# Mix stage: layer-norm apply moved to the Scalar engine, attention-sum scaling moved to GpSimd, pipeline slots rearranged

A Trainium2 kernel in raw Bass, reviewed for correctness before it was run.

## The reference

~~~python
import numpy as np
import jax
import jax.numpy as jnp
def _softmax(x, axis=-1):
    return jax.nn.softmax(x, axis=axis)
def _gelu(x):
    return jax.nn.gelu(x, approximate=True)
def _silu(x):
    return jax.nn.silu(x)
def _sigmoid(x):
    return jax.nn.sigmoid(x)
def _layernorm(x, axis=-1, eps=1e-05):
    m = jnp.mean(x, axis=axis, keepdims=True)
    v = jnp.var(x, axis=axis, keepdims=True)
    return (x - m) / jnp.sqrt(v + eps)
def _scatter_add(tgt, idx, src, axis=0):
    return tgt.at[idx].add(src)
def _segment_sum(src, seg, n):
    return jax.ops.segment_sum(src, seg, n)
kernel_name = 'mk_seq_preln_d2_jaxref_r4_8c9ef9'
def setup_inputs(seed: int=0):
    np.random.seed(seed)
    _w = jnp.asarray
    def _L0_attn_setup():
        import jax, jax.numpy as jnp
        import numpy as np
        B, L, D, H = (2, 512, 256, 16)
        Dh = D // H
        key = jax.random.key(seed)
        kx, kq, kk, kv, ko = jax.random.split(key, 5)
        scale = 1.0 / np.sqrt(D)
        return {'x': jax.random.normal(kx, (B, L, D), dtype=jnp.float32), 'Wq': jax.random.normal(kq, (D, H, Dh), dtype=jnp.float32) * scale, 'Wk': jax.random.normal(kk, (D, H, Dh), dtype=jnp.float32) * scale, 'Wv': jax.random.normal(kv, (D, H, Dh), dtype=jnp.float32) * scale, 'Wout': jax.random.normal(ko, (H, Dh, D), dtype=jnp.float32) * (1.0 / np.sqrt(D))}
    _L0_attn_in = _L0_attn_setup()
    def _L0_ffn_setup():
        import jax, jax.numpy as jnp
        import numpy as np
        B, S, D, O, E, K = (4, 512, 256, 256, 8, 2)
        key = jax.random.key(seed)
        ks = jax.random.split(key, 5)
        scale_in = 1.0 / np.sqrt(D)
        x = jax.random.normal(ks[0], (B, S, D), dtype=jnp.float32)
        gate_w = jax.random.uniform(ks[1], (E, D), jnp.float32, -scale_in, scale_in)
        gate_b = jax.random.uniform(ks[2], (E,), jnp.float32, -scale_in, scale_in)
        expert_w = jax.random.uniform(ks[3], (E, D, O), jnp.float32, -scale_in, scale_in)
        expert_b = jax.random.uniform(ks[4], (E, O), jnp.float32, -scale_in, scale_in)
        return {'x': x, 'gate_w': gate_w, 'gate_b': gate_b, 'expert_w': expert_w, 'expert_b': expert_b}
    _L0_ffn_in = _L0_ffn_setup()
    def _L1_attn_setup():
        import jax, jax.numpy as jnp
        import numpy as np
        EMBED_DIM = 256
        NUM_HEADS = 16
        HEAD_DIM = EMBED_DIM // NUM_HEADS
        NUM_LANDMARKS = 64
        REG = 1e-06
        BATCH = 2
        SEQ = 2048
        def _sq_dists(X, L):
            Xn = jnp.sum(X * X, axis=-1, keepdims=True)
            Ln = jnp.sum(L * L, axis=-1, keepdims=True)
            XL = jnp.einsum('bhnd,bhkd->bhnk', X, L)
            return jnp.maximum(Xn + jnp.swapaxes(Ln, -2, -1) - 2.0 * XL, 0.0)
        key = jax.random.key(seed)
        ks = jax.random.split(key, 10)
        s = 0.02
        inp = {'query': jax.random.normal(ks[0], (BATCH, SEQ, EMBED_DIM), dtype=jnp.float32), 'Wq': jax.random.normal(ks[1], (EMBED_DIM, EMBED_DIM), dtype=jnp.float32) * s, 'bq': jnp.zeros((EMBED_DIM,), jnp.float32), 'Wk': jax.random.normal(ks[2], (EMBED_DIM, EMBED_DIM), dtype=jnp.float32) * s, 'bk': jnp.zeros((EMBED_DIM,), jnp.float32), 'Wv': jax.random.normal(ks[3], (EMBED_DIM, EMBED_DIM), dtype=jnp.float32) * s, 'bv': jnp.zeros((EMBED_DIM,), jnp.float32), 'Wo': jax.random.normal(ks[4], (EMBED_DIM, EMBED_DIM), dtype=jnp.float32) * s, 'bo': jnp.zeros((EMBED_DIM,), jnp.float32), 'temperature': jnp.asarray(float(HEAD_DIM), jnp.float32), 'landmark_idx': jnp.arange(NUM_LANDMARKS, dtype=jnp.int32) * (SEQ // NUM_LANDMARKS)}
        return inp
    _L1_attn_in = _L1_attn_setup()
    def _L1_ffn_setup():
        import jax, jax.numpy as jnp
        import numpy as np
        key = jax.random.key(seed)
        kx, kw = jax.random.split(key)
        x = jax.random.normal(kx, (32, 1024, 256), dtype=jnp.float32)
        weight = jax.random.normal(kw, (256, 256), dtype=jnp.float32) * 0.01
        return {'x': x, 'weight': weight}
    _L1_ffn_in = _L1_ffn_setup()
    _d = {'L0_attn_x': _L0_attn_in['x'], 'L0_attn_Wq': _L0_attn_in['Wq'], 'L0_attn_Wk': _L0_attn_in['Wk'], 'L0_attn_Wv': _L0_attn_in['Wv'], 'L0_attn_Wout': _L0_attn_in['Wout'], 'L0_ffn_gate_w': _L0_ffn_in['gate_w'], 'L0_ffn_gate_b': _L0_ffn_in['gate_b'], 'L0_ffn_expert_w': _L0_ffn_in['expert_w'], 'L0_ffn_expert_b': _L0_ffn_in['expert_b'], 'L1_attn_Wq': _L1_attn_in['Wq'], 'L1_attn_bq': _L1_attn_in['bq'], 'L1_attn_Wk': _L1_attn_in['Wk'], 'L1_attn_bk': _L1_attn_in['bk'], 'L1_attn_Wv': _L1_attn_in['Wv'], 'L1_attn_bv': _L1_attn_in['bv'], 'L1_attn_Wo': _L1_attn_in['Wo'], 'L1_attn_bo': _L1_attn_in['bo'], 'L1_attn_temperature': _L1_attn_in['temperature'], 'L1_attn_landmark_idx': _L1_attn_in['landmark_idx'], 'L1_ffn_weight': _L1_ffn_in['weight']}
    _x0 = _d['L0_attn_x']
    _d['L0_attn_x'] = jax.random.normal(jax.random.fold_in(jax.random.key(seed), 1), (1, 4096, 256), dtype=_x0.dtype)
    del _x0
    return _d
def reference(L0_attn_x, L0_attn_Wq, L0_attn_Wk, L0_attn_Wv, L0_attn_Wout, L0_ffn_gate_w, L0_ffn_gate_b, L0_ffn_expert_w, L0_ffn_expert_b, L1_attn_Wq, L1_attn_bq, L1_attn_Wk, L1_attn_bk, L1_attn_Wv, L1_attn_bv, L1_attn_Wo, L1_attn_bo, L1_attn_temperature, L1_attn_landmark_idx, L1_ffn_weight):
    def _L0_attn_ref(x, Wq, Wk, Wv, Wout):
        import jax, jax.numpy as jnp
        import numpy as np
        B, L, D, H = (2, 512, 256, 16)
        Dh = D // H
        q = jnp.einsum('bld,dhe->blhe', x, Wq)
        k = jnp.einsum('bld,dhe->blhe', x, Wk)
        v = jnp.einsum('bld,dhe->blhe', x, Wv)
        a = jnp.einsum('bqhd,bkhd->bhqk', q, k) / Dh ** 0.5
        Lq = x.shape[1]
        mask = jnp.tril(jnp.ones((1, 1, Lq, Lq), dtype=jnp.bool_))
        NEG_INF = jnp.finfo(jnp.float32).min
        a = jnp.where(mask, a, NEG_INF)
        a = jax.nn.softmax(a, axis=-1)
        o = jnp.einsum('bhqk,bkhd->bqhd', a, v)
        return jnp.einsum('blhe,hed->bld', o, Wout)
    def _L0_ffn_ref(x, gate_w, gate_b, expert_w, expert_b):
        import jax, jax.numpy as jnp
        import numpy as np
        B, S, D, O, E, K = (4, 512, 256, 256, 8, 2)
        logits = jnp.einsum('bsd,ed->bse', x, gate_w) + gate_b
        if K < E:
            topv, topi = jax.lax.top_k(logits, K)
            keep = jax.nn.one_hot(topi, E, dtype=jnp.float32).sum(axis=-2)
            logits = jnp.where(keep > 0, logits, -jnp.inf)
        gate_score = jax.nn.softmax(logits, axis=-1)
        expert_out = jnp.einsum('bsd,edo->bseo', x, expert_w) + expert_b
        out = jnp.einsum('bseo,bse->bso', expert_out, gate_score)
        return out
    def _L1_attn_ref(query, Wq, bq, Wk, bk, Wv, bv, Wo, bo, temperature, landmark_idx):
        import jax, jax.numpy as jnp
        import numpy as np
        EMBED_DIM = 256
        NUM_HEADS = 16
        HEAD_DIM = EMBED_DIM // NUM_HEADS
        NUM_LANDMARKS = 64
        REG = 1e-06
        BATCH = 2
        SEQ = 2048
        def _sq_dists(X, L):
            Xn = jnp.sum(X * X, axis=-1, keepdims=True)
            Ln = jnp.sum(L * L, axis=-1, keepdims=True)
            XL = jnp.einsum('bhnd,bhkd->bhnk', X, L)
            return jnp.maximum(Xn + jnp.swapaxes(Ln, -2, -1) - 2.0 * XL, 0.0)
        b, n, _ = query.shape
        Q = (query @ Wq.T + bq).reshape(b, n, NUM_HEADS, HEAD_DIM).transpose(0, 2, 1, 3)
        K = (query @ Wk.T + bk).reshape(b, n, NUM_HEADS, HEAD_DIM).transpose(0, 2, 1, 3)
        V = (query @ Wv.T + bv).reshape(b, n, NUM_HEADS, HEAD_DIM).transpose(0, 2, 1, 3)
        landmarks = K[:, :, landmark_idx, :]
        C_Q = _sq_dists(Q, landmarks)
        C_K = _sq_dists(K, landmarks)
        W_sq = C_K[:, :, landmark_idx, :]
        Phi_Q = jnp.exp(-C_Q / temperature)
        Phi_K = jnp.exp(-C_K / temperature)
        W_kernel = jnp.exp(-W_sq / temperature) + REG * jnp.eye(NUM_LANDMARKS, dtype=query.dtype)
        Z = jnp.einsum('bhnk,bhnd->bhkd', Phi_K, V)
        Y = jnp.linalg.solve(W_kernel, Z)
        out_unnorm = jnp.einsum('bhnk,bhkd->bhnd', Phi_Q, Y)
        Phi_K_sum = jnp.sum(Phi_K, axis=-2)[..., None]
        norm = jnp.einsum('bhnk,bhko->bhno', Phi_Q, jnp.linalg.solve(W_kernel, Phi_K_sum))
        norm = jnp.maximum(norm, 1e-10)
        out = out_unnorm / norm
        out = out.transpose(0, 2, 1, 3).reshape(b, n, EMBED_DIM)
        return out @ Wo.T + bo
    def _L1_ffn_ref(x, weight):
        import jax, jax.numpy as jnp
        import numpy as np
        b_weight = jnp.sign(weight)
        return jnp.einsum('bsi,oi->bso', x, b_weight)
    x = L0_attn_x
    x = x + _L0_attn_ref(_layernorm(x, axis=-1), L0_attn_Wq, L0_attn_Wk, L0_attn_Wv, L0_attn_Wout)
    x = x + _L0_ffn_ref(_layernorm(x, axis=-1), L0_ffn_gate_w, L0_ffn_gate_b, L0_ffn_expert_w, L0_ffn_expert_b)
    x = x + _L1_attn_ref(_layernorm(x, axis=-1), L1_attn_Wq, L1_attn_bq, L1_attn_Wk, L1_attn_bk, L1_attn_Wv, L1_attn_bv, L1_attn_Wo, L1_attn_bo, L1_attn_temperature, L1_attn_landmark_idx)
    x = x + _L1_ffn_ref(_layernorm(x, axis=-1), L1_ffn_weight)
    return x
_drawn_inputs = setup_inputs
def setup_inputs(seed=0):
    import zlib
    import numpy as np
    out = dict(_drawn_inputs(seed))
    spreads = {'L1_attn_bq': (0.0, 0.8),
     'L1_attn_bk': (0.0, 0.8),
     'L1_attn_bv': (0.0, 0.285),
     'L1_attn_bo': (0.0, 0.1)}
    factors = {'L1_attn_Wq': 8.0, 'L1_attn_Wk': 8.0, 'L1_attn_Wv': 8.0}
    for name, (base, spread) in spreads.items():
        noise = np.random.default_rng([zlib.crc32(name.encode()), seed]).standard_normal(out[name].shape)
        drawn = base * np.exp(spread * noise) if base else spread * noise
        out[name] = jnp.asarray(drawn.astype(out[name].dtype))
    for name, factor in factors.items():
        out[name] = (out[name] * factor).astype(out[name].dtype)
    return out
~~~

## The kernel before

This version passed the check below.

Parts that the change does not touch are left out, as marked.

~~~python
from contextlib import ExitStack
import concourse.bass as bass
from concourse import mybir
F32 = mybir.dt.float32
BF16 = mybir.dt.bfloat16
I32 = mybir.dt.int32
ALU = mybir.AluOpType
ACT = mybir.ActivationFunctionType
AX = mybir.AxisListType.X
P = 128
N = 4096
D = 256
DC = D // P
H = 16
DH = D // H
T = 512
NT = N // T
SUB = T // P
G = 4
NG = H // G
E = 8
TOP = 2
M = 64
PAIRS = H // 2
LN_EPS = 1e-5
REG = 1e-6
NORM_MIN = 1e-10
MASKED = -3.0e38
def stage_sems(ctx, nc, stage, names):
    return {n: ctx.enter_context(nc.semaphore(f"{stage}_{n}")) for n in names}
# ... lines 31 to 36 left out
LOOP_SEMS = 54
# ... lines 38 to 48 left out
def bc(ap, axis, shape):
    return ap.unsqueeze(axis).broadcast_to(shape)
def ln_stats(dve, ch, x, st, mv, s_var):
    for s in range(SUB):
        ch.step(dve.bn_stats(st[:, s, :], x[:, s, :]))
    ch.wait()
    for s in range(SUB):
        dve.bn_aggr(mv[:, s, :], st[:, s, :]).then_inc(s_var, 1)
def ln_rstd(pool, ch, mv, rstd, neghalf, s_var, n_var, s_rstd):
    pool.wait_ge(s_var, n_var)
    ch.link(pool.tensor_scalar(rstd[:, :], mv[:, :, 1], LN_EPS, None, ALU.add))
    pool.tensor_tensor(rstd[:, :], rstd[:, :], neghalf[:, 0:SUB], ALU.pow).then_inc(s_rstd, 1)
def ln_apply(dve, x, xn, mv, rstd, s_rstd, n_rstd, s_xn):
    dve.wait_ge(s_rstd, n_rstd)
    for s in range(SUB):
        dve.tensor_scalar(xn[:, s, :], x[:, s, :], mv[:, s, 0:1], rstd[:, s:s + 1],
                          ALU.subtract, ALU.mult).then_inc(s_xn, 1)
def transpose_tile(pe, ps, bank, xn, ident, s_xn, n_xn, s_ps):
    for s in range(SUB):
        pe.wait_ge(s_xn, n_xn + s + 1)
        for c in range(DC):
            last = pe.transpose(ps[:, bank + c, s * P:(s + 1) * P], xn[:, s, c * P:(c + 1) * P], ident[:, :])
    last.then_inc(s_ps, 1)
def setup(nc, io, k, ps):
    names = ["w_in", "sgn_in", "gate_in", "small_in", "pool", "dve", "id_ok", "tr_ps", "tr_sb", "sgn"]
    with ExitStack() as ctx:
        sem = stage_sems(ctx, nc, "setup", names)
        raw = ctx.enter_context(nc.sbuf_tensor("raw", [P, 5, DC, D], F32))
        sgn = ctx.enter_context(nc.sbuf_tensor("sgn", [P, DC, D], F32))
        neg = ctx.enter_context(nc.sbuf_tensor("neg", [P, DC, D], F32))
        graw = ctx.enter_context(nc.sbuf_tensor("graw", [E, D], F32))
        zeros = ctx.enter_context(nc.sbuf_tensor("zeros", [P, 8, P], F32))
        idx = ctx.enter_context(nc.sbuf_tensor("idx", [P, M], I32))
        under = ctx.enter_context(nc.sbuf_tensor("under", [P, M], F32))
        m8 = ctx.enter_context(nc.sbuf_tensor("m8", [P, 8], F32))
        i8 = ctx.enter_context(nc.sbuf_tensor("i8", [P, 8, 8], F32))
        weights = [("L1_attn_Wq", k.wq1), ("L1_attn_Wk", k.wk1), ("L1_attn_Wv", k.wv1), ("L1_attn_Wo", k.wo1),
                   ("L1_ffn_weight", k.wf)]
        with nc.Block() as block:
# ... lines 88 to 164 left out
            def _(dve):
# ... lines 166 to 169 left out
                ch.wait()
                dve.tensor_tensor(sgn[:], sgn[:], neg[:], ALU.subtract).then_inc(sem["sgn"], 1)
                for i, (_, dst) in enumerate(weights):
                    dve.wait_ge(sem["tr_ps"], i + 1)
# ... lines 174 to 189 left out
def project(nc, io, k, ps, scr):
    XP, QP, VP = 0, 2, 6
    names = ["x_in", "dve", "pool", "var", "rstd", "xn", "xt_ps", "xt", "qk_ps", "v_ps", "p1", "rest", "p2", "p3", "v", "out"]
    with ExitStack() as ctx:
        sb = lambda n, shape, dt=F32: ctx.enter_context(nc.sbuf_tensor(n, shape, dt))
# ... lines 195 to 217 left out
        def step(i, start, products):
            with nc.Block() as block:
                @block.sync
                def _(sp):
                    if start:
                        sp.dma_start(x[:], io["L0_attn_x"].rearrange("o (i s p) d -> (o i) p s d", s=SUB, p=P)[i + 1]).then_inc(sem["x_in"], 16)
                    if products:
                        for a, dst in ((0, scr.q), (1, scr.k)):
                            for n, made in enumerate(("p1", "p2", "p3")):
                                sp.wait_ge(sem[made], 2 * (a + 1))
                                sp.dma_start(dst.rearrange("a (c p) (i n) -> i a p c n", c=DC, n=T)[i, n],
                                             part[:, a, n]).then_inc(sem["out"], 16)
                        sp.wait_ge(sem["v"], 1)
                        sp.dma_start(scr.v.rearrange("(i s p) n -> i p s n", s=SUB, p=P)[i],
# ... lines 232 to 234 left out
                def _(dve):
                    ch = Chain(dve, sem["dve"])
                    def remainder(o):
                        a, c = o // DC, o % DC
                        dve.wait_ge(sem["p1"], o + 1)
                        dve.scalar_tensor_tensor(out=rest[:, o, :], in0=ps[:, QP + o, :], scalar=scale[a], in1=part[:, a, 0, c, :],
                                                 op0=ALU.mult, op1=ALU.subtract).then_inc(sem["rest"], 1)
                    if products:
                        remainder(0)
# ... lines 244 to 254 left out
                def _(pool):
                    ch = Chain(pool, sem["pool"])
                    for o in range(4):
                        if products:
                            a, c = o // DC, o % DC
                            pool.wait_ge(sem["p2"], o + 1)
                            pool.tensor_tensor(part[:, a, 2, c, :], rest[:, o, :], part[:, a, 1, c, :], ALU.subtract).then_inc(sem["p3"], 1)
                        if start and o == 1:
                            ln_rstd(pool, ch, mv, rstd, k.neghalf, sem["var"], SUB, sem["rstd"])
# ... lines 264 to 280 left out
                def _(act):
                    def second(o):
                        a, c = o // DC, o % DC
                        act.wait_ge(sem["rest"], o + 1)
                        act.activation(part[:, a, 1, c, :], rest[:, o, :], ACT.Copy).then_inc(sem["p2"], 1)
                    if products:
                        for o in range(4):
                            a, c = o // DC, o % DC
                            act.wait_ge(sem["qk_ps"], o + 1)
                            act.activation(part[:, a, 0, c, :], ps[:, QP + o, :], ACT.Copy, scale=scale[a]).then_inc(sem["p1"], 1)
                            if o:
                                second(o - 1)
# ... lines 293 to 304 left out
TILES = [7, 0, 2, 6, 3, 1, 5, 4]
QSLOTS = 8
KROWS = 6 * DH
SROWS = KROWS + 2
QPARTS = (0, 0, 1, 1, 0, 2)
KPARTS = (0, 1, 0, 1, 2, 0)
MAXSLOTS = 3
OSLOTS = 4
AHEAD = 4
LEAD = 1
def tile(n):
    return TILES[n % len(TILES)]
def attend_schedule(first, end):
    HOP, ROWS_IN, LOAD, COPY = 0.15, 2.5, 2.5, 0.6
# ... lines 319 to 387 left out
def attend(nc, io, k, ps, scr):
    NTL = len(TILES)
# ... lines 390 to 392 left out
    LT = max(TILES[:LEAD]) + 1
    def off(n, c):
        return max(0, c - SUB * TILES[n]) * P
    names = [f"k_in{i}" for i in range(NT)] + [f"v_in{i}" for i in range(NT)] + [f"q_in{n}" for n in range(NTL)] + \
            [f"rows_in{n}" for n in range(NTL)] + [f"stored{n}" for n in range(NTL)] + \
            ["lead_in", "scores", "probs", "summed", "max_ps", "max_used", "neg_max", "turned", "out_sb", "dve", "ones"]
    with ExitStack() as ctx:
        sb = lambda n, shape, dt=F32: ctx.enter_context(nc.sbuf_tensor(n, shape, dt))
# ... lines 401 to 413 left out
        AV, RING = 4, 5
        def group(g, steps, first, end):
# ... lines 416 to 418 left out
            with nc.Block() as block:
# ... lines 420 to 566 left out
                def _(dve):
                    ch = Chain(dve, sem["dve"])
                    for i, u in enumerate(ring):
# ... lines 570 to 573 left out
                        if u[0] == "m":
# ... lines 575 to 578 left out
                            if (s, b, j) == (SUB - 1, t, G - 1):
# ... lines 580 to 585 left out
                                dve.scalar_tensor_tensor(out=cb[:, n % 2, :, :, 1], in0=nms, scalar=-1.0, in1=cb[:, n % 2, :, :, 0],
                                                         op0=ALU.mult, op1=ALU.subtract).then_inc(sem["neg_max"], 1)
                                dve.wait_ge(sem["neg_max"], n - first + 1)
                        else:
# ... lines 590 to 593 left out
                            dve.engine_nop().then_inc(sem["max_used"], 1)
                @block.gpsimd
                def _(pool):
                    if not whole:
                        pool.memset(kb[KROWS:SROWS, :, :], 1.0).then_inc(sem["ones"], 1)
                        pool.wait_ge(sem["ones"], 1)
            nc.all_engine_barrier(sems_to_clear=cleared(sem))
        lead_only = [st for st in attend_schedule(LEAD, NTL + LEAD) if st[0] in "mt" and st[1] >= NTL]
        group(-1, lead_only, NTL, NTL + LEAD)
        with nc.Fori(0, NG - 1) as g:
            group(g, attend_schedule(LEAD, NTL + LEAD), LEAD, NTL + LEAD)
        group(NG - 1, attend_schedule(LEAD, NTL), LEAD, NTL)
FINISH_NORM, FINISH_APPLY, START_SCALE, START_ADD, START_APPLY, START_GATE, START_PICK, START_BIAS = 0, 1, 2, 4, 6, 9, 11, 13
def mix(nc, io, k, ps, scr):
    XP, TP, EP, LP = 0, 2, 4, 7
    EBANKS = 3
    UNITS = SUB * E // 2
    names = ["x_in", "o_in", "den_in", "dve", "pool", "on", "o_ps", "var", "rstd", "xn", "tn_ps", "tn", "gl_ps", "expo",
             "expd", "gate", "gt_ps", "gt", "bias_ps", "e_ps", "e_used", "now", "x1_now", "gate_now", "f_var", "f_rstd", "f_xn",
             "f_ps", "f_out", "hot", "l_ps"]
    with ExitStack() as ctx:
        sb = lambda n, shape, dt=F32: ctx.enter_context(nc.sbuf_tensor(n, shape, dt))
        wsem = stage_sems(ctx, nc, "mixw", ["in_", "zero", "lrow", "lt_ps", "lt", "den", "inv", "stored"])
        sem = loop_sems(k.loop_sems, names)
        wout, we, eb = sb("w_out", [P, DC, D]), sb("w_e", [P, DC, E, D]), sb("e_bias", [E, D])
        o, den = sb("o_c", [P, DC, T]), sb("den_c", [P, DC, T])
        x = sb("x_c", [P, SUB, D])
        x1, xt, gate = sb("x1_c", [P, SUB, D]), sb("xt_c", [P, DC, T]), sb("gate", [P, SUB, E])
        x1n, xtn, gaten = sb("x1_next", [P, SUB, D]), sb("xt_next", [P, DC, T]), sb("gate_next", [P, SUB, E])
        xn, fn = sb("xn_c", [P, SUB, D]), sb("fn_c", [P, SUB, D])
        st, mv, rstd = sb("st_c", [P, SUB, 6]), sb("mv_c", [P, SUB, 2]), sb("rstd_c", [P, SUB])
        fst, fmv, frstd = sb("fst_c", [P, SUB, 6]), sb("fmv_c", [P, SUB, 2]), sb("frstd_c", [P, SUB])
        lg, gm, gs = sb("lg", [P, SUB, E]), sb("gm", [P, SUB]), sb("gs", [P, SUB])
        more, ties = sb("more", [P, SUB, E, E]), sb("ties", [P, SUB, E, E])
        rank, ex = sb("rank", [P, SUB, E]), sb("ex", [P, SUB, E])
        gt = sb("gt", [E, T])
        hot, tok = sb("hot", [P, SUB, M]), k.tok
        lx = sb("lx", [M, D])
        inv = sb("inv_den", [P, T])
        with nc.Block() as block:
            @block.sync
            def _(sp):
                for i in range(NT):
                    sp.dma_start(inv[i * H:(i + 1) * H, :], scr.o.rearrange("(h r) n -> r h n", h=H)[DH][:, i * T:(i + 1) * T])\
                      .then_inc(wsem["den"], 16)
                sp.dma_start(wout[:], io["L0_attn_Wout"].rearrange("(c h) e n -> (h e) c n", c=DC)).then_inc(wsem["in_"], 16)
                for e in range(E):
# ... lines 641 to 647 left out
            def _(dve):
                dve.wait_ge(wsem["den"], 16 * NT)
                dve.reciprocal(inv[:], inv[:]).then_inc(wsem["inv"], 1)
                dve.memset(hot[:], 0.0).then_inc(wsem["zero"], 1)
            @block.tensor
            def _(pe):
                pe.wait_ge(wsem["zero"], 1)
                pe.matmul(ps[0:M, LP, 0:D], hot[:, 0, :], hot[:].rearrange("p s m -> p (s m)"), start=True, stop=True).then_inc(wsem["lrow"], 1)
                pe.wait_ge(wsem["lrow"], 1)
        def half(ap, bank, s):
            return ap[:, bank + s // 2, (s % 2) * D:(s % 2 + 1) * D]
        def step(i, start, experts, finish):
            with nc.Block() as block:
                @block.sync
                def _(sp):
                    if start:
                        ov = scr.o.rearrange("(c h two e) (i n) -> i two c h e n", c=DC, two=2, e=DH, n=T)
                        rv = scr.r.rearrange("i (c h) n -> i c h n", c=DC)
                        for c in range(DC):
                            sp.dma_start(den[:, c], bc(rv[i + 1, c], 1, [H // DC, DH, T])).then_inc(sem["den_in"], 16)
                            sp.dma_start(o[:, c], ov[i + 1, 0, c]).then_inc(sem["o_in"], 16)
                        sp.dma_start(x[:], io["L0_attn_x"].rearrange("o (i s p) d -> (o i) p s d", s=SUB, p=P)[i + 1]).then_inc(sem["x_in"], 16)
                @block.tensor
                def _(pe):
                    def project_out():
                        pe.wait_ge(sem["on"], 1)
                        for s in range(SUB):
                            for c in range(DC):
                                mm = pe.matmul(half(ps, XP, s), o[:, c, s * P:(s + 1) * P], wout[:, c, :], start=(c == 0), stop=(c == DC - 1))
                            mm.then_inc(sem["o_ps"], 1)
                    def gate_logits():
                        pe.wait_ge(sem["tn"], 1)
                        for s in range(SUB):
                            for c in range(DC):
                                mm = pe.matmul(ps[:, XP, s * E:(s + 1) * E], xtn[:, c, s * P:(s + 1) * P], k.gate_w[:, c, :],
                                               start=(c == 0), stop=(c == DC - 1))
                        mm.then_inc(sem["gl_ps"], 1)
                    def gate_rows():
                        pe.wait_ge(sem["gate"], 1)
                        for s in range(SUB):
# ... lines 688 to 694 left out
                    def landmark_rows():
                        pe.wait_ge(sem["hot"], 1)
                        for s in range(SUB):
                            mm = pe.matmul(ps[0:M, LP, 0:D], hot[:, s, :], fn[:, s, :], start=False, stop=True, skip_group_check=True)
                        mm.then_inc(sem["l_ps"], 1)
                    for n in range(UNITS):
                        if experts:
                            s, e = n // (E // 2), 2 * (n % (E // 2))
                            if n % (E // 2) == 0:
                                pe.wait_ge(sem["now"], s + 1)
                            if n >= EBANKS:
                                pe.wait_ge(sem["e_used"], n - EBANKS + 1)
                            for c in range(DC):
                                mm = pe.matmul(ps[:, EP + n % EBANKS, :], xt[:, c, s * P:(s + 1) * P],
                                               we[:, c, e:e + 2, :].rearrange("p e n -> p (e n)"), start=(c == 0), stop=(c == DC - 1))
                            mm.then_inc(sem["e_ps"], 1)
                        if finish and n == FINISH_APPLY + 2:
                            transpose_tile(pe, ps, TP, fn, k.ident, sem["f_xn"], 0, sem["f_ps"])
                            landmark_rows()
                        if start and n == START_SCALE + 1:
                            project_out()
                        if start and n == START_APPLY + 1:
                            if finish:
                                pe.wait_ge(sem["f_out"], 1)
                            transpose_tile(pe, ps, TP, xn, k.ident, sem["xn"], 0, sem["tn_ps"])
                        if start and n == START_APPLY + 2:
                            gate_logits()
                        if start and n == START_PICK + 1:
                            gate_rows()
                        if start and n == START_PICK + 2:
                            gated_biases()
                @block.vector
                def _(dve):
                    ch = Chain(dve, sem["dve"])
                    def gate_ranks():
                        full = [P, SUB, E, E]
                        dve.wait_ge(sem["gl_ps"], 1)
                        ch.link(dve.tensor_tensor(lg[:], ps[:, XP, 0:SUB * E].rearrange("p (s e) -> p s e", s=SUB),
                                                  bc(k.gate_b[:, :], 1, [P, SUB, E]), ALU.add))
                        ch.step(dve.tensor_reduce(gm[:], lg[:], AX, ALU.max))
                        ch.step(dve.tensor_tensor(more[:], bc(lg[:], 2, full), bc(lg[:], 3, full), ALU.is_gt))
                        ch.step(dve.tensor_tensor(ties[:], bc(lg[:], 2, full), bc(lg[:], 3, full), ALU.is_equal))
                        ch.wait()
                        dve.tensor_tensor(lg[:], lg[:], bc(gm[:], 2, [P, SUB, E]), ALU.subtract).then_inc(sem["expd"], 1)
                        ch.link(dve.tensor_tensor(ties[:], ties[:], bc(k.before[:], 1, full), ALU.mult))
                        ch.step(dve.tensor_tensor(more[:], more[:], ties[:], ALU.add))
                    def gate_weights():
# ... lines 742 to 746 left out
                        ch.link(dve.reciprocal(gs[:], gs[:]))
                        dve.tensor_tensor(gaten[:], gaten[:], bc(gs[:], 2, [P, SUB, E]), ALU.mult).then_inc(sem["gate"], 1)
                    if experts:
                        dve.tensor_copy(gate[:], gaten[:]).then_inc(sem["gate_now"], 1)
                    for n in range(UNITS):
                        if experts:
# ... lines 753 to 760 left out
                                                             in1=(x1n if n == 0 else x1)[:, s, :], op0=ALU.mult, op1=ALU.add))
                            to = k.x2[:, bass.ds(i * SUB + s, 1), :].rearrange("p o d -> p (o d)") if e == E - 2 else x1[:, s, :]
                            dve.scalar_tensor_tensor(out=to, in0=bank[:, D:2 * D], scalar=gate[:, s, e + 1:e + 2],
                                                     in1=x1[:, s, :], op0=ALU.mult, op1=ALU.add).then_inc(sem["e_used"], 1)
                            if not e == E - 2:
                                dve.wait_ge(sem["e_used"], n + 1)
                        if finish and n == FINISH_NORM:
                            for s in range(SUB):
                                ch.step(dve.bn_stats(fst[:, s, :], k.x2[:, bass.ds((i - 1) * SUB + s, 1), :].rearrange("p o d -> p (o d)")))
                            ch.wait()
                            for s in range(SUB):
                                dve.bn_aggr(fmv[:, s, :], fst[:, s, :]).then_inc(sem["f_var"], 1)
                            ch.link(dve.tensor_tensor(hot[:], bc(k.idx[:, :], 1, [P, SUB, M]), bc(tok[:], 2, [P, SUB, M]), ALU.is_equal))
                            dve.tensor_scalar(tok[:], tok[:], float(T), None, ALU.add).then_inc(sem["hot"], 1)
                        if finish and n == FINISH_APPLY:
                            dve.wait_ge(sem["f_rstd"], 1)
                            for s in range(SUB):
                                dve.tensor_scalar(fn[:, s, :], k.x2[:, bass.ds((i - 1) * SUB + s, 1), :].rearrange("p o d -> p (o d)"),
                                                  fmv[:, s, 0:1], frstd[:, s:s + 1], ALU.subtract, ALU.mult).then_inc(sem["f_xn"], 1)
                        if start and n == START_SCALE:
                            dve.wait_ge(sem["den_in"], 32)
                            dve.wait_ge(sem["o_in"], 32)
                            dve.tensor_tensor(o[:], o[:], den[:], ALU.mult).then_inc(sem["on"], 1)
                        if start and n == START_ADD:
                            dve.wait_ge(sem["x_in"], 16)
                            if experts:
                                dve.wait_ge(sem["x1_now"], 1)
                            for s in range(SUB):
                                dve.wait_ge(sem["o_ps"], 2 * (s // 2) + 2)
                                ch.step(dve.tensor_tensor(x1n[:, s, :], x[:, s, :], half(ps, XP, s), ALU.add))
                            ch.wait()
                            ln_stats(dve, ch, x1n, st, mv, sem["var"])
                        if start and n == START_APPLY:
                            ln_apply(dve, x1n, xn, mv, rstd, sem["rstd"], 1, sem["xn"])
                        if start and n == START_GATE:
                            gate_ranks()
                        if start and n == START_PICK:
                            gate_weights()
                        if start and n == START_BIAS:
                            dve.wait_ge(sem["bias_ps"], 1)
                            for s in range(SUB):
                                ch.step(dve.tensor_tensor(x1n[:, s, :], x1n[:, s, :], half(ps, XP, s), ALU.add))
                @block.gpsimd
                def _(pool):
                    ch = Chain(pool, sem["pool"])
                    if experts:
                        pool.tensor_copy(x1[:, 1:], x1n[:, 1:]).then_inc(sem["x1_now"], 1)
                    if finish:
                        ln_rstd(pool, ch, fmv, frstd, k.neghalf, sem["f_var"], SUB, sem["f_rstd"])
                    if start:
                        ln_rstd(pool, ch, mv, rstd, k.neghalf, sem["var"], SUB, sem["rstd"])
                @block.scalar
                def _(act):
                    if experts:
                        for s in range(SUB):
                            act.activation(xt[:, :, s * P:(s + 1) * P], xtn[:, :, s * P:(s + 1) * P], ACT.Copy).then_inc(sem["now"], 1)
                    if finish:
                        act.wait_ge(sem["f_ps"], 1)
                        act.activation(k.xn3t[:, :, bass.ds((i - 1) * T, T)], ps[:, TP:TP + DC, :], ACT.Copy).then_inc(sem["f_out"], 1)
                    if start:
                        act.wait_ge(sem["tn_ps"], 1)
                        if experts:
                            act.wait_ge(sem["now"], SUB)
                        act.activation(xtn[:], ps[:, TP:TP + DC, :], ACT.Copy).then_inc(sem["tn"], 1)
                        act.wait_ge(sem["expd"], 1)
                        act.activation(ex[:], lg[:], ACT.Exp).then_inc(sem["expo"], 1)
                        act.wait_ge(sem["gt_ps"], 1)
                        act.activation(gt[:], ps[0:E, XP + 1, :], ACT.Copy).then_inc(sem["gt"], 1)
            nc.all_engine_barrier(sems_to_clear=cleared(sem))
        step(-1, start=True, experts=False, finish=False)
        step(0, start=True, experts=True, finish=False)
        with nc.Fori(1, NT - 1) as i:
            step(i, start=True, experts=True, finish=True)
# ... lines 834 to 847 left out
NROW, OROW = 64, 96
LROWS = OROW + 1
def landmark_operands(nc, io, k, ps, la, lk, scr):
    with ExitStack() as ctx:
        sb = lambda n, shape, dt=F32: ctx.enter_context(nc.sbuf_tensor(n, shape, dt))
# ... lines 853 to 856 left out
        with nc.Block() as block:
            @block.tensor
            def _(pe):
                for c in range(DC):
                    for ic in range(DC):
                        mm = pe.matmul(ps[:, 0, c * M:(c + 1) * M], k.wk1[:, ic, c * P:(c + 1) * P], k.lxt[:, ic, :],
                                       start=(ic == 0), stop=(ic == DC - 1))
                mm.then_inc(sem["l_ps"], 1)
                pe.wait_ge(sem["sq"], 2)
                pe.matmul(ps[NROW:NROW + 32, 1, 0:G * M], k.sel[:, :], sql[:].rearrange("p g m -> p (g m)"), start=True, stop=True,
# ... lines 867 to 877 left out
            def _(dve):
                ch = Chain(dve, sem["dve"])
                ch.step(dve.memset(lk[OROW:LROWS], 1.0))
                for g in range(G):
                    ch.step(dve.tensor_copy(la[NROW:NROW + 32, g], k.blk1[NROW:NROW + 32]))
                dve.wait_ge(sem["l_ps"], 1)
                for g in range(G):
                    r, c = 64 * (g % 2), g // 2
                    ch.step(dve.tensor_scalar(lk[0:64, g, :], ps[r:r + 64, 0, c * M:(c + 1) * M], k.bk1[r:r + 64, c:c + 1], None, ALU.add))
                ch.wait()
                for g in range(G):
                    ch.step(dve.tensor_tensor(la[0:64, g], bc(lk[0:64, g, :], 1, [64, G, M]), k.blk2[:], ALU.mult))
                dve.tensor_tensor(sql[:], lk[0:64], lk[0:64], ALU.mult).then_inc(sem["sq"], 1)
                ch.wait()
                dve.tensor_tensor(sq[:], laf[0:64], laf[0:64], ALU.mult).then_inc(sem["sq"], 1)
                dve.wait_ge(sem["n_ps"], 2)
                ch.step(dve.tensor_copy(lk[NROW:NROW + 32], ps[NROW:NROW + 32, 1, 0:G * M].rearrange("p (g m) -> p g m", g=G)))
                ch.link(dve.tensor_copy(laf[OROW:LROWS].rearrange("p (b g) m -> p b (g m)", b=2), ps[OROW:LROWS, 2:4, :]))
                dve.engine_nop().then_inc(sem["ready"], 1)
                dve.wait_ge(sem["w_ps"], 1)
                dve.tensor_scalar(wm[:].rearrange("p (b h) m -> p b (h m)", b=2), ps[0:M, 4:6, :], 0.0, None, ALU.max).then_inc(sem["w"], 1)
                dve.wait_ge(sem["w"], 2)
                dve.tensor_tensor(wm[:], wm[:], bc(k.regi[:], 1, [M, H, M]), ALU.add).then_inc(sem["w"], 1)
            @block.scalar
            def _(act):
                act.wait_ge(sem["w"], 1)
                act.activation(wm[:], wm[:], ACT.Exp, scale=k.negt[0:M, 0:1]).then_inc(sem["w"], 1)
            @block.sync
            def _(sp):
# ... lines 907 to 922 left out
def operand_act(act, ps, a, b, sq, sem, PB, NB):
    for g in range(G):
        r, c = 64 * (g % 2), g // 2
        act.wait_ge(sem["a_ps"], c + 1)
        act.activation(a[0:64, g, :], ps[r:r + 64, PB + c, :], ACT.Identity, bias=b[r:r + 64, c:c + 1]).then_inc(sem["a_in"], 1)
    act.wait_ge(sem["a_in"], G)
    act.activation(sq[:], a[0:64], ACT.Square).then_inc(sem["sq"], 1)
# ... lines 930 to 932 left out
OPERAND = ["a_ps", "a_in", "sq", "an_ps", "an_in"]
KEY_STEPS = (("D0",), ("D1",), ("K0",), ("Z0", "D2"), ("D3",), ("Z1",), ("K1", "Z2"), ("V", "Z3", "N"))
def keys(nc, io, k, ps, scr, winv, zt, acc):
    KP, PV, CP, ZP = 0, 1, 2, 6
    SWEEPS = M // NT
    with ExitStack() as ctx:
        sb = lambda n, shape, dt=F32: ctx.enter_context(nc.sbuf_tensor(n, shape, dt))
# ... lines 940 to 969 left out
        def step(i, start, features):
            with nc.Block() as block:
# ... lines 972 to 1026 left out
                def _(dve):
                    ch = Chain(dve, sem["dve"])
                    def sweep(p):
# ... lines 1030 to 1038 left out
                        ch.link(dve.tensor_tensor(u[:], bc(sc[:], 2, [P, 8, M]), bc(col[:], 1, [P, 8, M]), ALU.mult))
                        dve.tensor_tensor(w[:], w[:], u[:], ALU.subtract).then_inc(sem["swept"], 1)
                        dve.wait_ge(sem["swept"], p + 1)
                    if features:
                        dve.tensor_copy(spread[:], k.spread[:, bass.ds(i, 1), :].rearrange("p o n -> p (o n)")).then_inc(sem["spread"], 1)
                    for p in range(SWEEPS):
                        if features:
# ... lines 1046 to 1053 left out
                def _(act):
                    def shift(c):
# ... lines 1056 to 1058 left out
                        for h in range(2):
                            act.activation(a[0:64, 2 * c + h, :], ps[64 * h:64 * h + 64, KP, :], ACT.Identity,
                                           bias=k.bk1[64 * h:64 * h + 64, c:c + 1]).then_inc(sem["a_in"], 1)
                    for s in range(SUB + 1):
                        if features:
# ... lines 1064 to 1071 left out
                            if s > 0:
                                act.wait_ge(sem["clamp"], s)
                                if s > 2:
                                    act.wait_ge(sem["z_ps"], s - 2)
                                    act.wait_ge(sem["acc"], s - 2)
                                act.activation(phi[:, (s - 1) % 2], cl[:, (s - 1) % 2], ACT.Exp, scale=k.negt[:, 0:1]).then_inc(sem["phi"], 1)
                    if start:
                        if not features:
# ... lines 1080 to 1098 left out
        with nc.Block() as block:
            @block.vector
            def _(dve):
                dve.scalar_tensor_tensor(out=w[:], in0=own.rearrange("p i j -> p j i"), scalar=2.0, in1=w[:],
                                         op0=ALU.mult, op1=ALU.subtract).then_inc(wsem["done"], 1)
            @block.sync
            def _(sp):
# ... lines 1106 to 1112 left out
def solve(nc, io, k, ps, winv, zt, acc):
    with ExitStack() as ctx:
        sb = lambda n, shape, dt=F32: ctx.enter_context(nc.sbuf_tensor(n, shape, dt))
        sem = stage_sems(ctx, nc, "solve", ["zt", "s_ps", "z_ps", "z", "y_ps", "y"])
        z = sb("z_s", [P, PAIRS, 2 * DH + 2])
        with nc.Block() as block:
            @block.vector
            def _(dve):
                dve.tensor_tensor(zt[:].rearrange("p c (h m) -> p c h m", m=M), ps[:, 6:8, :].rearrange("p c (h m) -> p c h m", m=M),
                                  bc(k.headmask[:], 1, [P, DC, 8, M]), ALU.mult).then_inc(sem["zt"], 1)
                dve.wait_ge(sem["z_ps"], 1)
                for r in range(PAIRS):
# ... lines 1125 to 1127 left out
                dve.tensor_tensor(z[:, :, 2 * DH:], bc(ps[:, 2, 0:PAIRS], 2, [P, PAIRS, 2]), bc(k.half[:, :], 1, [P, PAIRS, 2]),
                                  ALU.mult).then_inc(sem["z"], 1)
                dve.wait_ge(sem["y_ps"], 1)
                yv = ps[:, 3, 0:PAIRS * 64].rearrange("p (r n) -> p r n", n=64)
# ... lines 1132 to 1148 left out
def landmarks(nc, io, k, ps, scr):
    with ExitStack() as ctx:
        sb = lambda n, shape, dt=F32: ctx.enter_context(nc.sbuf_tensor(n, shape, dt))
        winv = sb("winv", [P, PAIRS, P])
        zt, acc = sb("zt", [P, DC, T]), sb("acc", [P, H * M])
        with ExitStack() as inner:
            lk = inner.enter_context(nc.sbuf_tensor("lk", [P, G, M], F32))
# ... lines 1156 to 1158 left out
OUT_PROJECT, WEIGH, START_QUERIES, OUT_NORM = 3, 3, 5, 5
def queries(nc, io, k, ps, out):
    BP, QP, CP, YP = 0, 2, 4, 6
    with ExitStack() as ctx:
        sb = lambda n, shape, dt=F32: ctx.enter_context(nc.sbuf_tensor(n, shape, dt))
# ... lines 1164 to 1179 left out
        def step(i, start, features, output):
            with nc.Block() as block:
# ... lines 1182 to 1188 left out
                def _(pe):
# ... lines 1190 to 1194 left out
                    def linear():
                        pe.wait_ge(sem["xt"], 1)
                        for s in range(SUB):
                            for c in range(DC):
                                mm = pe.matmul(half(BP, s), xt4[:, c, s * P:(s + 1) * P], k.wf[:, c, :], start=(c == 0), stop=(c == DC - 1))
                            mm.then_inc(sem["f_ps"], 1)
                    def weigh(c):
                        pe.wait_ge(sem["phi"], 4 * c + 4)
# ... lines 1203 to 1230 left out
                def _(dve):
                    ch = Chain(dve, sem["dve"])
                    def normalise(c):
# ... lines 1234 to 1236 left out
                        if output and c == 0:
                            dve.wait_ge(sem["o_ps"], SUB)
                        dve.tensor_tensor(ot[:, c], ps[:, (YP, CP)[c], :], nr[:, c], ALU.mult).then_inc(sem["on"], 1)
                    for r in range(PAIRS):
                        if features:
                            dve.wait_ge(sem["c_ps"], r + 1)
                            if r >= 2:
                                dve.wait_ge(sem["phi"], r - 1)
                            dve.tensor_scalar(cl[:, r % 2], ps[:, CP + r % 2, :], 0.0, None, ALU.max).then_inc(sem["clamp"], 1)
                        if output and r == OUT_PROJECT:
                            dve.wait_ge(sem["xb"], 1)
# ... lines 1248 to 1258 left out
                    if output:
                        for s in range(SUB):
                            dve.wait_ge(sem["f_ps"], 2 * (s // 2) + 2)
                            dve.tensor_tensor(x4[:, s, :], x3[:, s, :], half(BP, s), ALU.add).then_inc(sem["res"], 1)
                @block.gpsimd
# ... lines 1264 to 1270 left out
                def _(act):
                    for r in range(PAIRS):
                        if features:
                            act.wait_ge(sem["clamp"], r + 1)
                            act.activation(phi[:, r], cl[:, r % 2], ACT.Exp, scale=k.negt[:, 0:1]).then_inc(sem["phi"], 1)
                    if output:
                        act.wait_ge(sem["xt_ps"], 1)
# ... lines 1278 to 1291 left out
def build(nc, io, out, stages=("project", "attend", "mix", "landmarks", "queries")):
    scr = Names()
    scr.q = nc.dram_tensor("q_parts", (3, D, N), BF16, kind="Internal").ap()
    scr.k = nc.dram_tensor("k_parts", (3, D, N), BF16, kind="Internal").ap()
    scr.v = nc.dram_tensor("v_ones", (N, H * 2 * DH), F32, kind="Internal").ap()
    scr.o = nc.dram_tensor("attn_sums", (H * 2 * DH, N), F32, kind="Internal").ap()
    scr.r = nc.dram_tensor("weight_sums_inverse", (NT, H, T), F32, kind="Internal").ap()
    scr.w = nc.dram_tensor("kernel_matrix", (H, M, M), F32, kind="Internal").ap()
    scr.wi = nc.dram_tensor("kernel_inverse", (H, M, M), F32, kind="Internal").ap()
    with ExitStack() as ctx:
        sb = lambda n, shape, dt=F32: ctx.enter_context(nc.sbuf_tensor(n, shape, dt))
        ps = ctx.enter_context(nc.psum_tensor("ps", [P, 8, T], F32))
        k = Names()
        k.loop_sems = [ctx.enter_context(nc.semaphore(f"loop_{i}")) for i in range(LOOP_SEMS)]
# ... lines 1306 to 1342 left out
_INS = ["L0_attn_x", "L0_attn_Wq", "L0_attn_Wk", "L0_attn_Wv", "L0_attn_Wout", "L0_ffn_gate_w", "L0_ffn_gate_b",
        "L0_ffn_expert_w", "L0_ffn_expert_b", "L1_attn_Wq", "L1_attn_bq", "L1_attn_Wk", "L1_attn_bk", "L1_attn_Wv",
        "L1_attn_bv", "L1_attn_Wo", "L1_attn_bo", "L1_attn_temperature", "L1_attn_landmark_idx", "L1_ffn_weight"]
def kernel(**inputs):
# ... lines 1347 to 1352 left out
    for name in _INS:
# ... lines 1354 to 1357 left out
        io[name] = nc.dram_tensor(f"in_{name}", a.shape, _mybir.dt.from_np(a.dtype), kind="ExternalInput").ap()
    out = nc.dram_tensor("out_x", (1, N, D), F32, kind="ExternalOutput").ap()
# ... lines 1360 to 1363 left out
~~~

## The change

The mix loop's Vector engine carries the expert accumulation, so the change takes other work off it. Both layer-norm applications become one Scalar-engine affine per row block, `x * rstd + (-mean * rstd)`, with the offset computed on GpSimd. The scaling of attention sums by the inverse denominators also moves to GpSimd and is done per channel half, so the first half can start when its own loads arrive. The unit numbers at which the Tensor and Vector engines take up each side task are reset to match the new latencies.

~~~diff
--- before.py
+++ after.py
@@ -62,8 +62,16 @@
     dve.wait_ge(s_rstd, n_rstd)
     for s in range(SUB):
         dve.tensor_scalar(xn[:, s, :], x[:, s, :], mv[:, s, 0:1], rstd[:, s:s + 1],
                           ALU.subtract, ALU.mult).then_inc(s_xn, 1)
+def ln_offset(pool, ch, mv, rstd, off, s_rstd, n_rstd, s_off):
+    pool.wait_ge(s_rstd, n_rstd)
+    ch.link(pool.tensor_tensor(off[:, :], mv[:, :, 0], rstd[:, :], ALU.mult))
+    pool.tensor_scalar(off[:, :], off[:, :], -1.0, None, ALU.mult).then_inc(s_off, 1)
+def ln_affine(act, part, xn, rstd, off, s_off, n_off, s_xn):
+    act.wait_ge(s_off, n_off)
+    for s in range(SUB):
+        act.activation(xn[:, s, :], part(s), ACT.Identity, bias=off[:, s:s + 1], scale=rstd[:, s:s + 1]).then_inc(s_xn, 1)
 def transpose_tile(pe, ps, bank, xn, ident, s_xn, n_xn, s_ps):
     for s in range(SUB):
         pe.wait_ge(s_xn, n_xn + s + 1)
         for c in range(DC):
@@ -602,16 +610,16 @@
         group(-1, lead_only, NTL, NTL + LEAD)
         with nc.Fori(0, NG - 1) as g:
             group(g, attend_schedule(LEAD, NTL + LEAD), LEAD, NTL + LEAD)
         group(NG - 1, attend_schedule(LEAD, NTL), LEAD, NTL)
-FINISH_NORM, FINISH_APPLY, START_SCALE, START_ADD, START_APPLY, START_GATE, START_PICK, START_BIAS = 0, 1, 2, 4, 6, 9, 11, 13
+FINISH_NORM, FINISH_HOT, FINISH_TURN, START_OUT, START_ADD, START_TURN, START_GATE, START_PICK, START_BIAS = 0, 1, 3, 4, 5, 9, 11, 13, 14
 def mix(nc, io, k, ps, scr):
     XP, TP, EP, LP = 0, 2, 4, 7
     EBANKS = 3
     UNITS = SUB * E // 2
     names = ["x_in", "o_in", "den_in", "dve", "pool", "on", "o_ps", "var", "rstd", "xn", "tn_ps", "tn", "gl_ps", "expo",
              "expd", "gate", "gt_ps", "gt", "bias_ps", "e_ps", "e_used", "now", "x1_now", "gate_now", "f_var", "f_rstd", "f_xn",
-             "f_ps", "f_out", "hot", "l_ps"]
+             "f_ps", "f_out", "hot", "l_ps", "off", "f_off"]
     with ExitStack() as ctx:
         sb = lambda n, shape, dt=F32: ctx.enter_context(nc.sbuf_tensor(n, shape, dt))
         wsem = stage_sems(ctx, nc, "mixw", ["in_", "zero", "lrow", "lt_ps", "lt", "den", "inv", "stored"])
         sem = loop_sems(k.loop_sems, names)
@@ -622,8 +630,9 @@
         x1n, xtn, gaten = sb("x1_next", [P, SUB, D]), sb("xt_next", [P, DC, T]), sb("gate_next", [P, SUB, E])
         xn, fn = sb("xn_c", [P, SUB, D]), sb("fn_c", [P, SUB, D])
         st, mv, rstd = sb("st_c", [P, SUB, 6]), sb("mv_c", [P, SUB, 2]), sb("rstd_c", [P, SUB])
         fst, fmv, frstd = sb("fst_c", [P, SUB, 6]), sb("fmv_c", [P, SUB, 2]), sb("frstd_c", [P, SUB])
+        off, foff = sb("off_c", [P, SUB]), sb("foff_c", [P, SUB])
         lg, gm, gs = sb("lg", [P, SUB, E]), sb("gm", [P, SUB]), sb("gs", [P, SUB])
         more, ties = sb("more", [P, SUB, E, E]), sb("ties", [P, SUB, E, E])
         rank, ex = sb("rank", [P, SUB, E]), sb("ex", [P, SUB, E])
         gt = sb("gt", [E, T])
@@ -669,9 +678,9 @@
                         sp.dma_start(x[:], io["L0_attn_x"].rearrange("o (i s p) d -> (o i) p s d", s=SUB, p=P)[i + 1]).then_inc(sem["x_in"], 16)
                 @block.tensor
                 def _(pe):
                     def project_out():
-                        pe.wait_ge(sem["on"], 1)
+                        pe.wait_ge(sem["on"], DC)
                         for s in range(SUB):
                             for c in range(DC):
                                 mm = pe.matmul(half(ps, XP, s), o[:, c, s * P:(s + 1) * P], wout[:, c, :], start=(c == 0), stop=(c == DC - 1))
                             mm.then_inc(sem["o_ps"], 1)
@@ -707,22 +716,22 @@
                             for c in range(DC):
                                 mm = pe.matmul(ps[:, EP + n % EBANKS, :], xt[:, c, s * P:(s + 1) * P],
                                                we[:, c, e:e + 2, :].rearrange("p e n -> p (e n)"), start=(c == 0), stop=(c == DC - 1))
                             mm.then_inc(sem["e_ps"], 1)
-                        if finish and n == FINISH_APPLY + 2:
+                        if finish and n == FINISH_TURN:
                             transpose_tile(pe, ps, TP, fn, k.ident, sem["f_xn"], 0, sem["f_ps"])
                             landmark_rows()
-                        if start and n == START_SCALE + 1:
+                        if start and n == START_OUT:
                             project_out()
-                        if start and n == START_APPLY + 1:
+                        if start and n == START_TURN:
                             if finish:
                                 pe.wait_ge(sem["f_out"], 1)
                             transpose_tile(pe, ps, TP, xn, k.ident, sem["xn"], 0, sem["tn_ps"])
-                        if start and n == START_APPLY + 2:
+                        if start and n == START_TURN + 1:
                             gate_logits()
+                        if start and n == START_PICK:
+                            gate_rows()
                         if start and n == START_PICK + 1:
-                            gate_rows()
-                        if start and n == START_PICK + 2:
                             gated_biases()
                 @block.vector
                 def _(dve):
                     ch = Chain(dve, sem["dve"])
@@ -769,19 +778,11 @@
                                 ch.step(dve.bn_stats(fst[:, s, :], k.x2[:, bass.ds((i - 1) * SUB + s, 1), :].rearrange("p o d -> p (o d)")))
                             ch.wait()
                             for s in range(SUB):
                                 dve.bn_aggr(fmv[:, s, :], fst[:, s, :]).then_inc(sem["f_var"], 1)
+                        if finish and n == FINISH_HOT:
                             ch.link(dve.tensor_tensor(hot[:], bc(k.idx[:, :], 1, [P, SUB, M]), bc(tok[:], 2, [P, SUB, M]), ALU.is_equal))
                             dve.tensor_scalar(tok[:], tok[:], float(T), None, ALU.add).then_inc(sem["hot"], 1)
-                        if finish and n == FINISH_APPLY:
-                            dve.wait_ge(sem["f_rstd"], 1)
-                            for s in range(SUB):
-                                dve.tensor_scalar(fn[:, s, :], k.x2[:, bass.ds((i - 1) * SUB + s, 1), :].rearrange("p o d -> p (o d)"),
-                                                  fmv[:, s, 0:1], frstd[:, s:s + 1], ALU.subtract, ALU.mult).then_inc(sem["f_xn"], 1)
-                        if start and n == START_SCALE:
-                            dve.wait_ge(sem["den_in"], 32)
-                            dve.wait_ge(sem["o_in"], 32)
-                            dve.tensor_tensor(o[:], o[:], den[:], ALU.mult).then_inc(sem["on"], 1)
                         if start and n == START_ADD:
                             dve.wait_ge(sem["x_in"], 16)
                             if experts:
                                 dve.wait_ge(sem["x1_now"], 1)
@@ -789,10 +790,8 @@
                                 dve.wait_ge(sem["o_ps"], 2 * (s // 2) + 2)
                                 ch.step(dve.tensor_tensor(x1n[:, s, :], x[:, s, :], half(ps, XP, s), ALU.add))
                             ch.wait()
                             ln_stats(dve, ch, x1n, st, mv, sem["var"])
-                        if start and n == START_APPLY:
-                            ln_apply(dve, x1n, xn, mv, rstd, sem["rstd"], 1, sem["xn"])
                         if start and n == START_GATE:
                             gate_ranks()
                         if start and n == START_PICK:
                             gate_weights()
@@ -806,19 +805,28 @@
                     if experts:
                         pool.tensor_copy(x1[:, 1:], x1n[:, 1:]).then_inc(sem["x1_now"], 1)
                     if finish:
                         ln_rstd(pool, ch, fmv, frstd, k.neghalf, sem["f_var"], SUB, sem["f_rstd"])
+                        ln_offset(pool, ch, fmv, frstd, foff, sem["f_rstd"], 1, sem["f_off"])
                     if start:
+                        for c in range(DC):
+                            pool.wait_ge(sem["den_in"], 16 * (c + 1))
+                            pool.wait_ge(sem["o_in"], 16 * (c + 1))
+                            pool.tensor_tensor(o[:, c], o[:, c], den[:, c], ALU.mult).then_inc(sem["on"], 1)
                         ln_rstd(pool, ch, mv, rstd, k.neghalf, sem["var"], SUB, sem["rstd"])
+                        ln_offset(pool, ch, mv, rstd, off, sem["rstd"], 1, sem["off"])
                 @block.scalar
                 def _(act):
                     if experts:
                         for s in range(SUB):
                             act.activation(xt[:, :, s * P:(s + 1) * P], xtn[:, :, s * P:(s + 1) * P], ACT.Copy).then_inc(sem["now"], 1)
                     if finish:
+                        ln_affine(act, lambda s: k.x2[:, bass.ds((i - 1) * SUB + s, 1), :].rearrange("p o d -> p (o d)"),
+                                  fn, frstd, foff, sem["f_off"], 1, sem["f_xn"])
                         act.wait_ge(sem["f_ps"], 1)
                         act.activation(k.xn3t[:, :, bass.ds((i - 1) * T, T)], ps[:, TP:TP + DC, :], ACT.Copy).then_inc(sem["f_out"], 1)
                     if start:
+                        ln_affine(act, lambda s: x1n[:, s, :], xn, rstd, off, sem["off"], 1, sem["xn"])
                         act.wait_ge(sem["tn_ps"], 1)
                         if experts:
                             act.wait_ge(sem["now"], SUB)
                         act.activation(xtn[:], ps[:, TP:TP + DC, :], ACT.Copy).then_inc(sem["tn"], 1)
~~~

## The check

The check is the build for the chip, then a run in the instruction-level simulator with its race detector on. The run must end, and the outputs must be finite and agree with the reference within bounds. The ways it can end:

A. it passes
B. a data race: two accesses to the same memory (SBUF, PSUM or DRAM) that nothing orders, a PSUM bank conflict among them
C. a semaphore race: a wait that different increments can meet, or an increment or clear that is not ordered with a wait and can change what the wait sees
D. deadlock or hang: instructions wait on each other for ever, whether the build finds the cycle, the simulator stops, or the run times out
E. NaN or inf turns up in an output or on the way
F. wrong values: finite, but they differ from the reference by more than the check allows
G. a read of memory that was never written or still holds another tile's data, or an access out of bounds
H. the build refuses the kernel: no space, an operand or instruction that the hardware rules do not allow, or a check of the builder such as low-precision accumulation
I. the chip stops the program with an error

## The review, before the run

**Loads of `o` and `den` (least trusted).** Each step with `start` issues five DMAs on the sync queue with no wait between them: den 0, o 0, den 1, o 1 and `x`. Both `den` loads do `.then_inc(sem["den_in"], 16)`, and both `o` loads share `o_in`. The old consumer waited for the total, `dve.wait_ge(sem["den_in"], 32)`, which only both completions can reach.

The new consumer runs `pool.wait_ge(sem["den_in"], 16 * (c + 1))`. At c=0 it waits for 16 while two increments of 16 are outstanding. Either DMA, or a mixture of their per-engine increments, can satisfy it.

The Trainium skill's "DMA: Bandwidth & Descriptors" says that DMAs on one queue do not complete in order, and that two in flight on one semaphore can pass the first threshold early. Here the outermost source dimension is 8 heads. If the access pattern is carried as written, each DMA uses 8 engines and the sequencer posts the other 8 counts at once. Two DMAs then give 8 + 8 = 16 before any data lands.

Nothing else orders `den[:, 0]` or `o[:, 0]` before `pool.tensor_tensor(o[:, c], o[:, c], den[:, c], ALU.mult)`. The c=1 wait of 32 is sound but comes after the c=0 multiply. The attend stage keeps separate semaphores (`k_in{i}`, `v_in{i}`, `q_in{n}`). The first call, `step(-1, start=True, ...)`, already contains the pattern.

**Other semaphore counts.** `on` gets two increments from GpSimd and PE waits for `DC` = 2. `xn` and `f_xn` get four from ACT, and the transpose waits for 1 to 4. `off` and `f_off` get one each. The name list grows from 31 to 33, below `LOOP_SEMS = 54`. The barrier clears them each step.

**Layer-norm chain.** DVE writes `x1n` and waits on its chain. `bn_aggr` then raises `var`, GpSimd computes `rstd` and waits for it, then computes `off`. ACT waits for `off`, which covers `x1n`, `mv` and `rstd` transitively. The intermediate `off` write goes through `ch.link`.

**Overwrite of `x1n` at unit 14.** ACT's reads precede `xn`, which PE awaits before `tn_ps`. Then `tn` and `gl_ps` follow, and DVE waits for `gl_ps` at unit 11. Safe.

**`k.x2`.** ACT reads row block i-1, written in the previous step behind the barrier. DVE writes block i. Disjoint.

**PSUM.** Banks 2–3 hold the finish transpose at unit 3. ACT drains them, and PE waits for `f_out` before the unit 9 transpose. Banks 0–1 go from projection to logits to gate rows to biases, each behind the previous reader through `xn`, `gate` and `gt`. Experts keep banks 4–6 behind `e_used`, and bank 7 is unchanged.

**Deadlock.** PE at unit 13 issues its expert matmul before `gate_rows`, so DVE reaches `gate_weights` in its own unit 13. At unit 14 PE issues its matmul and biases, and DVE consumes both. GpSimd's finish work needs only DVE unit 0, so `on` is raised before PE's unit 4 needs it. ACT's finish work needs PE unit 3, and its start work needs DVE unit 5. No cycle.

**Build.** GpSimd touches only SBUF. ACT takes `[P, 1]` scale and bias, both forms already used elsewhere. The two new tiles take 16 bytes per partition each.

**Numerics.** `x * rstd - mean * rstd` in fp32 differs from subtract-then-multiply only by rounding, since the mean is small beside the spread.

The one suspicion no code line closes is the threshold of 16 on a semaphore shared by two in-flight loads. It could pass only if the detector treats same-queue DMA completions as ordered. A data-race report on `o` or `den` would be the same fault under another name.

Chances: A 14%, B 7%, C 73%, D 2%, E 1%, F 1%, G 1%, H 1%, I 0%.

Forecast: C.

## The result

The version failed with a semaphore race.

~~~text
SemaphoreRace: Pool (I-11570) waits for semaphore $102 loop_2 >= 16, which can be met by SP (I-11472) (incremented it to 16) and also by SP (I-11474) (incremented it to 32): on hardware the wait may pass after either.
~~~

## The repair

A later version passed the same check. Against the failing version:

~~~diff
--- before.py
+++ after.py
@@ -803,20 +803,21 @@
                 def _(pool):
                     ch = Chain(pool, sem["pool"])
                     if experts:
                         pool.tensor_copy(x1[:, 1:], x1n[:, 1:]).then_inc(sem["x1_now"], 1)
                     if finish:
                         ln_rstd(pool, ch, fmv, frstd, k.neghalf, sem["f_var"], SUB, sem["f_rstd"])
                         ln_offset(pool, ch, fmv, frstd, foff, sem["f_rstd"], 1, sem["f_off"])
                     if start:
                         for c in range(DC):
-                            pool.wait_ge(sem["den_in"], 16 * (c + 1))
-                            pool.wait_ge(sem["o_in"], 16 * (c + 1))
+                            if c == 0:
+                                pool.wait_ge(sem["den_in"], 16 * DC)
+                                pool.wait_ge(sem["o_in"], 16 * DC)
                             pool.tensor_tensor(o[:, c], o[:, c], den[:, c], ALU.mult).then_inc(sem["on"], 1)
                         ln_rstd(pool, ch, mv, rstd, k.neghalf, sem["var"], SUB, sem["rstd"])
                         ln_offset(pool, ch, mv, rstd, off, sem["rstd"], 1, sem["off"])
                 @block.scalar
                 def _(act):
                     if experts:
                         for s in range(SUB):
                             act.activation(xt[:, :, s * P:(s + 1) * P], xtn[:, :, s * P:(s + 1) * P], ACT.Copy).then_inc(sem["now"], 1)
                     if finish:
~~~

## Why

**The fault.** In each step with `start`, the sync queue issues two `den` loads and two `o` loads with no wait between them. Both `den` loads end in `.then_inc(sem["den_in"], 16)`, and both `o` loads raise `o_in` by 16. The change moved the scaling to GpSimd and put a threshold in front of each half:

`pool.wait_ge(sem["den_in"], 16 * (c + 1))`
`pool.wait_ge(sem["o_in"], 16 * (c + 1))`

For c = 0 the threshold is 16, while the two outstanding loads will raise the semaphore by 32 in all. If the load of half 1 finishes first, the count is 16 and the wait passes although half 0 has not landed. The multiply of `o[:, 0]` by `den[:, 0]` then has nothing ordering it after its own loads. For c = 1 the threshold is 32, which only both completions can reach.

**The message.** `loop_2` is the third semaphore of the loop pool, and `den_in` is the third entry of `names` in `mix`. The body of `loop_sems` is not printed, so that mapping is read from the order. It fits the rest: a Pool wait for 16, met by one SP increment to 16 and another to 32. The two SP instructions are numbered I-11472 and I-11474. That agrees with the code order of `den` half 0, `o` half 0, `den` half 1. The tool objects that the same wait can be met after either of the two loads.

**Why the earlier version passed.** The Vector engine waited for `sem["den_in"]` and `sem["o_in"]` at 32 and then scaled both halves in one instruction. A threshold equal to the whole sum does not depend on the order of completion.

**The repair.** Before the first half it waits once for `16 * DC`, which is 32, on each semaphore. Both loads of each tensor have then landed, and the second half needs no wait of its own. This is a cure and not a silencing: the missing order between load and multiply is now there, whichever load finishes first. The price is that half 0 no longer starts before half 1 has arrived. Two semaphores per tensor, one for each half, would keep the early start within the 54 of `LOOP_SEMS`, since `names` would grow from 33 to 35 (not run).

**What has nothing to do with it.** The repair touches only these two waits. The move of the scaling to GpSimd, the two increments of `on` against `pe.wait_ge(sem["on"], DC)`, `ln_offset`, `ln_affine`, the `off` and `f_off` semaphores and the new unit numbers all stand unchanged in the version that passed.

**What is not settled.** The message names one semaphore only. The wait on `o_in` has the same form and the repair changes it too, but no run shows it reported by itself. The message does not say which trip it belongs to; `step(-1, start=True, ...)` is the first call that contains the pattern.

## On a chip

Yes, it could do harm: GpSimd could multiply half 0 of `o` and `den` before those loads have landed, and so use old or unwritten data without any error. This rests on the Trainium skill's "DMA: Bandwidth & Descriptors", which says that copies on one queue may finish out of order and reports stale reads on trn2 when two copies in flight shared one semaphore. This kernel was not run on a chip.

## The review in hindsight

The review forecast the right letter and named the line. The deciding step was to set the new threshold against the increments in flight: "At c=0 it waits for 16 while two increments of 16 are outstanding." It compared this with the old wait for the total of 32 and noted that the c = 1 wait is sound but comes after the c = 0 multiply.

It also checked whether another dependency ordered the first half's loads before the multiply and found none, so the partial wait was the only protection. The arithmetic on engine counts, 8 + 8 = 16, was stated on the condition that the access pattern is carried as written. The run neither confirms nor needs it, because two whole completions in either order already give the ambiguity that the tool reports.

The places it called safe, among them the layer-norm chain, the PSUM banks and the deadlock walk, are unchanged in the version that passed.

## What to carry to other kernels

When a wait for the total of several DMAs is split into a wait per piece, add up the count that semaphore already holds and what every DMA in flight can put on it. If the DMAs are issued with no wait between them and the threshold is less than that sum, completions other than the intended one can meet it, even when all the DMAs come from one queue. Either wait for the full sum, as the repair does, or give each piece in flight its own semaphore, as the Trainium skill's "DMA: Bandwidth & Descriptors" advises.
